# A change to a kernel

A Trainium2 kernel in raw Bass. Each change is traced through the code before it is run; then its result is given, and at the end why.

## The inputs

The reference program's inputs, by name, type and shape:

~~~text
x: float32 [4, 512, 256]
ctx_1024: float32 [4, 512, 256]
g_xattn: float32 [2]
g_ffn: float32 [2]
L0_xattn_Wq: float32 [256, 256]
L0_xattn_bq: float32 [256]
L0_xattn_Wk: float32 [256, 256]
L0_xattn_bk: float32 [256]
L0_xattn_Wv: float32 [256, 256]
L0_xattn_bv: float32 [256]
L0_xattn_Wo: float32 [256, 256]
L0_xattn_bo: float32 [256]
L0_ffn_router_w: float32 [8, 256]
L0_ffn_router_b: float32 [8]
L0_ffn_expert_weights: float32 [8, 256, 256]
L1_xattn_Wq: float32 [256, 256]
L1_xattn_bq: float32 [256]
L1_xattn_Wk: float32 [256, 256]
L1_xattn_bk: float32 [256]
L1_xattn_Wv: float32 [256, 256]
L1_xattn_bv: float32 [256]
L1_xattn_Wo: float32 [256, 256]
L1_xattn_bo: float32 [256]
L1_ffn_w1: float32 [1024, 256]
L1_ffn_w2: float32 [256, 1024]
~~~

## The kernel

This version passes the check below. Parts that the changes do not touch are left out, as marked.

~~~python
from contextlib import ExitStack
import concourse.bass as bass
from concourse import mybir
F32 = mybir.dt.float32
F32R = mybir.dt.float32r
BF16 = mybir.dt.bfloat16
U32 = mybir.dt.uint32
ALU = mybir.AluOpType
ACT = mybir.ActivationFunctionType
AX = mybir.AxisListType
RADD = bass.bass_isa.ReduceOp.add
P = 128
B, S, D = 4, 512, 256
H, DH = 16, 16
L = 2
NP = L * B
NT = S // P
NC = D // P
NE = 8
HID = 4 * D
GH = 4
NG = H // GH
# ... lines 23 to 25 left out
HALF = 64
LEAD = 6
RING = 2
LN_EPS = 1e-5
MOE_EPS = 1e-10
# ... lines 31 to 37 stand in the diff
    def __call__(self, kind, mult=1, add=0):
        return mult * self.n.get(kind, 0) + add
    def piece(self):
        return sum(self.n.get(k, 0) for k in XKINDS)
# ... lines 42 to 49 left out
def work_table():
    at = {}
    def put(p, s, *items):
# ... lines 53 to 129 stand in the diff
        p, u = G // H, G % H
        w = G + LEAD
        if 0 <= w < NP * H:
            out.append(("S", (w, half)))
        if 0 <= G < NP * H:
# ... lines 135 to 148 left out
        out += work.get(slot, [])
    return out
def walk(ops, n):
    ops.get("INIT", lambda: None)()
    for kind, args in table():
# ... lines 154 to 159 stand in the diff
            return ctx.enter_context(nc.sbuf_tensor(name, shape, dt))
        def ps(name, shape, dt=F32):
            return ctx.enter_context(nc.psum_tensor(name, shape, dt))
        def sem(name):
            return ctx.enter_context(nc.semaphore(name))
        kd = nc.dram_tensor("kd", [NP, NC, P, SLOTS, S], F32, kind="Internal").ap()
        qd = nc.dram_tensor("qd", [NP, NC, P, SLOTS, S], F32, kind="Internal").ap()
        wq = [sb(f"wq{l}", [P, NC, D]) for l in range(L)]
        wk = [sb(f"wk{l}", [P, NC, D]) for l in range(L)]
        wv = [sb(f"wv{l}", [P, NC, D]) for l in range(L)]
        wo = [sb(f"wo{l}", [P, NC, D]) for l in range(L)]
        bqc = sb("bqc", [P, L, NC])
        bkc = sb("bkc", [P, L, NC])
        bvb = sb("bvb", [P, L, D])
        bob = sb("bob", [P, L, D])
        rwt = sb("rwt", [P, NC, NE])
        rbb = sb("rbb", [P, NE])
        moe = sb("moe", [P, NC, NE * D])
        w1q = sb("w1q", [P, NC, HID], BF16)
# ... lines 179 to 183 left out
        wmean = sb("wmean", [P, 2])
        wth = sb("wth", [P, 4])
# ... lines 186 to 191 stand in the diff
        ks = sb("ks", [P, H // 2, S], F32R)
        vg = sb("vg", [P, 2, NT, H, 32])
        pt = sb("pt", [P, RING, GH, S])
# ... lines 195 to 199 left out
        on = sb("on", [P, NT, D])
        ont = sb("ont", [P, NC, S])
        xs = sb("xs", [P, B, NT, D])
        xn = sb("xn", [P, NT, D])
# ... lines 204 to 210 stand in the diff
        rt = sb("rt", [P, 5, NT, NE])
        re = sb("re", [P, NT, 2, NE])
        rsm = sb("rsm", [P, 8, NT])
        ridx = sb("ridx", [P, NT, 8], U32)
# ... lines 215 to 220 stand in the diff
        xi = sb("xi", [P, NT, D], BF16)
        xit = sb("xit", [P, NC, S], BF16)
        am = sb("am", [P, 6, NT])
        psS = ps("psS", [P, 2, S])
        psT = ps("psT", [P, 2, S])
        psO = ps("psO", [P, S])
        psA = ps("psA", [P, S])
        psX = ps("psX", [P, 2, S])
        c_k = [sem(f"c_k{l}") for l in range(L)]
        c_q = [sem(f"c_q{l}") for l in range(L)]
        c_v = [sem(f"c_v{l}") for l in range(L)]
        c_o = sem("c_o")
        c_gates = sem("c_gates")
        c_bo = sem("c_bo")
        c_rt = sem("c_rt")
        c_moe = sem("c_moe")
        c_raw = sem("c_raw")
        c_pool = sem("c_pool")
        c_tanh = sem("c_tanh")
        d_ctx = [sem(f"d_ctx{r}") for r in range(2)]
        d_x = [sem(f"d_x{b}") for b in range(B)]
# ... lines 242 to 253 left out
        pe_xt = sem("pe_xt")
# ... lines 255 to 258 left out
        pe_xb = sem("pe_xb")
        pe_f1 = sem("pe_f1")
        pe_ht = sem("pe_ht")
        pe_f2 = sem("pe_f2")
        a_exp = sem("a_exp")
# ... lines 264 to 267 left out
        a_ot = sem("a_ot")
        a_rexp = sem("a_rexp")
# ... lines 270 to 275 stand in the diff
        v_quant = sem("v_quant")
        v_max = sem("v_max")
        v_norm = sem("v_norm")
        v_vv = sem("v_vv")
        v_st = sem("v_st")
        v_op = sem("v_op")
        v_rt = sem("v_rt")
        v_me = sem("v_me")
        v_xq = sem("v_xq")
# ... lines 285 to 307 stand in the diff
            return d.rearrange("(c p) o -> p c o", p=P)
        def tokens(a, b):
            return a[b].rearrange("(t p) d -> p t d", p=P)
        block = ctx.enter_context(nc.Block())
        @block.sync
        def _(sp):
            n = Count()
            due = Due()
            def load(dst, src, sm):
                sp.dma_start(dst, src).then_inc(sm, 16)
            def init():
                load(xs[:, 0], tokens(x, 0), d_x[0])
                load(wk[0][:], weight(Wk[0]), c_k[0])
# ... lines 321 to 330 stand in the diff
                if due(pe_split, n("SPLIT")):
                    sp.wait_ge(pe_split, n("SPLIT"))
                load(ctxb[:, p % 2], weight(ctxT[p % B]), d_ctx[p % 2])
            def split(what, p, c):
                i = n("SPLIT")
                at, pr = (kd if what == "K" else qd)[p], parts[:, i % 2]
# ... lines 337 to 344 left out
            def reload(p, g):
                c, r0 = g // 2, g % 2 * GH * DH
# ... lines 347 to 358 left out
            def max_rows(g):
# ... lines 360 to 362 left out
                for k in range(MP):
                    for half in range(2):
                        row, src = HALF * half + KR + k, k * GH * NT + half * 2 * NT
                        sp.dma_start(qs[row:row + 1, 2 * g:2 * g + 2, :].bitcast(F32)
                                     .rearrange("p h (t q) -> p (h t) q", q=P),
                                     mt[src:src + 2 * NT, i % 2, :]).then_inc(d_m[i % 2], 16)
            def xout(b, t):
# ... lines 370 to 376 stand in the diff
        def _(pool):
            n = Count()
# ... lines 379 to 446 stand in the diff
                p1, p2 = (mp[:, i % 2, k * w:(k + 1) * w] for k in range(MP))
                top = mx[:, i % 2].rearrange("p a b -> p (a b)")
# ... lines 449 to 452 left out
                g.tensor_copy(p1.bitcast(F32R), top).then_inc(p_m, 1)
                if due(p_m, 2 * i + 1):
                    pool.wait_ge(p_m, 2 * i + 1)
                g.tensor_tensor(p2.bitcast(F32R), top, p1, ALU.subtract).then_inc(p_m, 1)
            def abs_all():
# ... lines 458 to 486 stand in the diff
            due = Due()
# ... lines 488 to 494 stand in the diff
                if last[b]:
                    if due(*last[b]):
                        pe.wait_ge(*last[b])
                sm, mult, add = freed[kind]
                last[b] = (sm, n(kind, mult, add))
                return psX[:, b, :]
            def init():
                if due(c_pool, POOL_ID):
                    pe.wait_ge(c_pool, POOL_ID)
            def split(what, p, c):
                l = p // B
                o = bank("SPLIT")
                if what == "Q":
                    if due(c_q[l], 32):
                        pe.wait_ge(c_q[l], 32)
                    if due(a_xt, n("XT")):
                        pe.wait_ge(a_xt, n("XT"))
                    w, src = wq[l], xnt
# ... lines 513 to 520 stand in the diff
                i.then_inc(pe_split, 1)
            def vv(p, half):
                l = p // B
                o = bank("VV")
                if due(c_v[l], 32):
                    pe.wait_ge(c_v[l], 32)
                if due(d_ctx[p % 2], 16 * (p // 2 + 1)):
                    pe.wait_ge(d_ctx[p % 2], 16 * (p // 2 + 1))
                for t in range(2):
                    for k in range(NC):
                        i = mm(o[:, t * D:(t + 1) * D], ctxb[:, p % 2, k, (2 * half + t) * P:(2 * half + t + 1) * P],
                               wv[l][:, k, :], start=k == 0, stop=k == NC - 1)
# ... lines 533 to 540 stand in the diff
            def s_pair(w, half):
                g, a, k = w // GH % NG, w % GH // 2, 2 * (w % 2) + half
                if w % GH == 0 and half == 0:
# ... lines 544 to 549 left out
                for r in range(2):
                    at = HALF * r
# ... lines 552 to 554 left out
            def t_pair(G, half):
                g, k, no = G // GH % NG, G % GH, G // GH
                if k == 0 and half == 0:
                    if due(d_m[no % 2], 64 * (no // 2 + 1)):
# ... lines 559 to 564 stand in the diff
                           qs[at:at + KR + MP, 2 * g + half, :], start=True, stop=True)
                i.then_inc(pe_t, 1)
            def pv_quad(s):
                p, g, k = s // H, s // GH % NG, s % GH
                if due(a_exp, 2 * (s + 1)):
                    pe.wait_ge(a_exp, 2 * (s + 1))
# ... lines 571 to 629 left out
            def experts(b, t, e2):
                o = bank("ME")
                if due(c_moe, 32):
                    pe.wait_ge(c_moe, 32)
                for k in range(NC):
# ... lines 635 to 666 stand in the diff
            def f2(b, t):
                o = bank("F2")
                if due(a_ht, n("F2") + 1):
                    pe.wait_ge(a_ht, n("F2") + 1)
# ... lines 671 to 677 left out
        def _(act):
# ... lines 679 to 681 left out
            def bank():
                return psX[:, n.piece() % 2, :]
            def load(dst, src, sm):
                act.dma_start(dst, src).then_inc(sm, 16)
            def init():
# ... lines 687 to 710 stand in the diff
            def split(what, p, c):
                o = bank()
                i, l = n("SPLIT"), p // B
                bias = (bkc if what == "K" else bqc)[:, l, c:c + 1]
                if due(pe_split, i + 1):
                    act.wait_ge(pe_split, i + 1)
                if due((c_k if what == "K" else c_q)[l], 32):
                    act.wait_ge((c_k if what == "K" else c_q)[l], 32)
                if due(p_split, i - 1):
                    act.wait_ge(p_split, i - 1)
                if due(d_p[i % 2], 32 * (i // 2)):
# ... lines 722 to 727 stand in the diff
                    act.wait_ge(pe_xt, n("XT") + 1)
                if due(pe_split, n("SPLIT")):
                    act.wait_ge(pe_split, n("SPLIT"))
                if due(pe_me, n("ME")):
                    act.wait_ge(pe_me, n("ME"))
                if due(pe_rt, n("RT")):
                    act.wait_ge(pe_rt, n("RT"))
                a(xnt[:, c, :], o, ACT.Copy).then_inc(a_xt, 1)
# ... lines 736 to 755 left out
            def mt_(g):
# ... lines 757 to 761 left out
                a(mt[:, i % 2, :].bitcast(F32R), psA[0:MP * GH * NT, 0:P], ACT.Copy).then_inc(a_mt, 1)
            def router():
# ... lines 764 to 785 stand in the diff
                if due(pe_ht, i + 1):
                    act.wait_ge(pe_ht, i + 1)
                if due(pe_f2, i - 1):
# ... lines 789 to 795 stand in the diff
            due = Due()
# ... lines 797 to 803 stand in the diff
                    dve.wait_ge(c_bo, 32)
                for l in range(L):
                    v.tensor_scalar(bob[:, l, :], bob[:, l, :], gt[:, l:l + 1], None, ALU.mult).then_inc(v_bob, 1)
            def stats(b, t):
                i = n("ST")
                r = i // NT % 2
                if due(d_x[b], 16):
                    dve.wait_ge(d_x[b], 16)
                if due(v_op, n("OP")):
                    dve.wait_ge(v_op, n("OP"))
                if due(v_me, n("ME", 2)):
                    dve.wait_ge(v_me, n("ME", 2))
                if due(v_st, 2 * i - 2 * NT):
                    dve.wait_ge(v_st, 2 * i - 2 * NT)
# ... lines 818 to 825 stand in the diff
                l = p // B
                if due(pe_vv, n("VV") + 1):
                    dve.wait_ge(pe_vv, n("VV") + 1)
                if due(c_pool, POOL_VG):
                    dve.wait_ge(c_pool, POOL_VG)
                if due(c_v[l], 32):
                    dve.wait_ge(c_v[l], 32)
# ... lines 833 to 838 left out
            def raw(k):
                return hh[:, 2 * k:2 * k + 2, :].rearrange("p a b -> p (a b)")
            def abs_sum(k):
# ... lines 842 to 844 left out
            def scales():
# ... lines 846 to 939 left out
            def router3():
# ... lines 941 to 978 left out
                if due(v_me, n("ME", 2)):
                    dve.wait_ge(v_me, n("ME", 2))
                v.tensor_tensor(coef[:], re[:, :, 0, :], re[:, :, 1, :], ALU.add).then_inc(v_rt, 1)
            def experts(b, t, e2):
# ... lines 983 to 990 stand in the diff
                    e = 2 * e2 + k
                    if e:
                        if due(v_me, n("ME", 2, k)):
# ... lines 994 to 1027 stand in the diff
                v.tensor_scalar(big, big, Q_EPS, None, ALU.max).then_inc(v_hq, 1)
                if due(v_hq, i + 2):
                    dve.wait_ge(v_hq, i + 2)
                v.tensor_scalar(deq, big, dqf[:, 1:2], None, ALU.mult).then_inc(v_hq, 1)
                v.reciprocal(inv, big).then_inc(v_hq, 1)
                if due(v_hq, i + 4):
                    dve.wait_ge(v_hq, i + 4)
                v.tensor_scalar(inv, inv, 127.0, None, ALU.mult).then_inc(v_hq, 1)
            def f2(b, t):
# ... lines 1037 to 1049 stand in the diff
    import numpy as np
    import concourse.bacc as bacc
    from concourse.bass_utils import run_bass_kernel_spmd
# ... lines 1053 to 1067 left out
    ctxT = arg("ctxT", np.asarray(inputs["ctx_1024"]).transpose(0, 2, 1))
    gx, gf = arg("g_xattn", inputs["g_xattn"]), arg("g_ffn", inputs["g_ffn"])
    wq, bq, wk, bk = both("Wq", True), both("bq", True), both("Wk", True), both("bk", True)
    wv, bv, wo, bo = both("Wv", True), both("bv", False), both("Wo", True), both("bo", False)
    rw = arg("router_w", np.asarray(inputs["L0_ffn_router_w"]).T)
    rb = arg("router_b", inputs["L0_ffn_router_b"])
    ew = arg("experts", np.asarray(inputs["L0_ffn_expert_weights"]).transpose(1, 0, 2).reshape(D, NE * D))
    w1 = arg("w1", np.asarray(inputs["L1_ffn_w1"]).T)
    w2 = arg("w2", np.asarray(inputs["L1_ffn_w2"]).T)
# ... lines 1077 to 1080 left out
~~~

## The check

Each version is built for the chip and then run in the instruction-level simulator with its race detector on. The run must end, and the outputs must be finite and agree with the reference within bounds. A version can fail by a data race, a semaphore race, a deadlock, NaN or inf, wrong values, a read of memory that it has not written, or a refusal by the build. The simulator fills memory that was never written with NaN and refuses most reads of bytes that still belong to an earlier tile. The race detector takes semaphore waits and drains, with what follows from them, as order. Queue order serves between TensorE's matmuls and transposes, except in the row-tile case below; on another engine it does not order a compute instruction's write after an earlier compute instruction's read, whatever the distance. It also counts as data races, when nothing orders them, two engines on one PSUM bank and 32-partition quadrant, reads included; two matmuls from different row tiles of one tiling mode into one bank and quadrant; and two Pool instructions in which different Q7 cores both read or both write the same 16 partitions, the cores being counted from each operand's start partition. A wait on an engine's compute instruction covers its earlier compute instructions. Most reads of SBUF or PSUM bytes last written under another tensor's name are refused, padding included.

## Change 1, to the kernel above

~~~diff
--- before.py
+++ after.py
@@ -31,7 +31,7 @@
 Q_EPS = 1e-5
 MAGIC = 12582912.0
 SCALE = DH ** -0.5
-XKINDS = ("SPLIT", "VV", "XT", "OT", "OP", "RT", "ME", "XB", "F1", "HT", "F2")
+XKINDS = ("SPLIT", "VV", "XT", "OT", "OP", "RT", "ME", "XB", "HT", "F2")
 class Count:
     def __init__(self):
         self.n = {}
@@ -53,77 +53,102 @@
         at.setdefault(2 * H * p + s, []).extend(items)
     def st(p, s, b, *tiles):
         put(p, s, *[("ST", (b, t)) for t in tiles])
+    def pair(p, s, kind, *args, step=1):
+        for c in range(NC):
+            put(p, s + c * step, (kind, (*args, c)))
+    lead = -1
+    put(lead, 20, ("SPLIT", ("K", 0, 1)))
+    put(lead, 21, ("SPLIT", ("Q", 0, 1)))
+    pair(lead, 22, "VV", 0)
+    for t in range(NT):
+        st(lead, 20 + t, 1, t)
+        st(lead, 24 + t, 2, t)
+        st(0, t, 3, t)
+    put(lead, 22, ("LD", ("bo",)), ("BOB", ()))
+    put(lead, 23, ("LN", (1, 0, NT)), ("LD", ("raw",)))
+    put(lead, 24, ("LD", ("k1",)), ("BIAS", (0, 0)))
+    put(lead, 27, ("LN", (2, 0, NT)), ("LD", ("x3",)))
+    put(lead, 26, ("RELOAD", (0, 2)))
+    put(lead, 27, ("RELOAD", (0, 3)), ("BIAS", (1, 0)))
+    pair(lead, 24, "XT")
+    pair(lead, 26, "SPLIT", "Q", 1)
+    pair(lead, 28, "XT")
+    pair(lead, 30, "SPLIT", "Q", 2)
+    pair(0, 0, "SPLIT", "K", 1, step=2)
+    pair(0, 1, "VV", 1, step=2)
+    put(0, 3, ("LN", (3, 0, NT)), ("LD", ("o",)))
+    put(0, 4, ("BIAS", (2, 0)))
+    pair(0, 5, "XT")
+    pair(0, 7, "SPLIT", "Q", 3)
+    put(0, 8, ("LD", ("rt",)), ("BIAS", (3, 0)))
+    pair(0, 10, "SPLIT", "K", 4)
+    put(0, 12, ("CTX", (2,)), ("LD", ("moe",)))
+    pair(0, 13, "SPLIT", "K", 5)
+    put(0, 15, ("CTX", (3,)), ("LD", ("v1",)), ("LD", ("q1",)))
+    pair(0, 17, "SPLIT", "K", 2, step=2)
+    pair(0, 21, "SPLIT", "K", 3, step=2)
+    put(0, 9, ("ABS", (0,)))
+    put(0, 12, ("ABS", (1,)))
+    put(0, 15, ("ABSALL", ()))
+    put(0, 20, ("SCALES", ()))
     for k in range(2):
-        put(-1, 20 + k, ("VV", (0, k)))
-    for t in range(NT):
-        st(-1, 22 + t, 1, t)
-        st(-1, 28 + t, 2, t)
-        st(0, 4 + t, 3, t)
-    put(-1, 25, ("LN", (1, 0)))
-    put(-1, 31, ("LN", (2, 0)))
-    put(0, 8, ("LN", (3, 0)))
-    for p, s, q, b in ((-1, 27, 29, 1), (0, 2, 4, 2), (0, 11, 13, 3)):
-        for c in range(NC):
-            put(p, s + c, ("XT", (c,)))
-            put(p, q + c, ("SPLIT", ("Q", b, c)))
-    put(0, 1, ("SPLIT", ("K", 1, 0)))
-    put(0, 9, ("SPLIT", ("K", 1, 1)))
-    put(0, 6, ("VV", (1, 0)))
-    put(0, 7, ("VV", (1, 1)))
-    for k in range(2):
-        put(0, 16 + 2 * k, ("ABS", (k,)))
         for i in range(2):
-            put(0, 24 + 4 * k + 2 * i, ("QUANT", (k, i)))
-    put(0, 19, ("ABSALL", ()))
-    put(0, 22, ("SCALES", ()))
-    for p in range(1, NP + 1):
+            put(0, 22 + 4 * k + 2 * i, ("QUANT", (k, i)))
+    for p in range(1, NP):
         l, b = (p - 1) // B, (p - 1) % B
         if p < NP - 1:
-            put(p, 1, ("SPLIT", ("K", p + 1, 0)))
             put(p, 2, ("VV", (p + 1, 0)))
-            put(p, 9, ("VV", (p + 1, 1)))
-            put(p, 15 if l == 0 else 13, ("SPLIT", ("K", p + 1, 1)))
-            if p < NP - 2:
+            put(p, 14 if l == 0 else 11, ("VV", (p + 1, 1)))
+            if p + 1 >= B + 2:
+                put(p, 0, ("SPLIT", ("K", p + 1, 0)))
+                put(p, 12, ("SPLIT", ("K", p + 1, 1)))
+            if 2 <= p < NP - 2:
                 put(p, 4, ("CTX", (p + 2,)))
         if 2 <= p <= B + 1:
             st(p, 0, p - 2, NT - 1)
-            put(p, 0, ("LN", (p - 2, 1)))
-            for c in range(NC):
-                put(p, 3 + c, ("XT", (c,)))
-                put(p, 10 + c, ("SPLIT", ("Q", B + p - 2, c)))
-        for c in range(NC):
-            put(p, 5 + c, ("OT", (c,)))
-            put(p, 7 + c, ("OP", (l, b, c)))
-        st(p, 8, b, 0, 1)
-        st(p, 9, b, 2, 3)
-        put(p, 9, ("LN", (b, None)))
+            put(p, 0, ("LN", (p - 2, 0, NT)))
+            pair(p, 3, "XT")
+            pair(p, 9, "SPLIT", "Q", B + p - 2)
+            put(p, 20, ("BIAS", (p - 2, 1)))
+        pair(p, 5, "OT")
+        pair(p, 7, "OP", l, b)
+        st(p, 7, b, 0, 1)
+        st(p, 8, b, 2, 3)
+        put(p, 8, ("LN", (b, 0, NT)))
         if l == 0:
-            put(p, 12, ("XT", (0,)))
-            put(p, 13, ("XT", (1,)))
-            put(p, 14, ("RT", ()), ("R1", ()))
-            put(p, 15, ("R2", ()))
-            put(p, 16, ("R3", ()))
+            pair(p, 11, "XT")
+            put(p, 13, ("RT", ()), ("R1", ()))
+            put(p, 14, ("R2", ()))
+            put(p, 15, ("R3", ()))
             for k in range(NT * NE // 2):
                 put(p, 16 + k, ("ME", (b, k // (NE // 2), k % (NE // 2))))
             for t in range(NT - 1):
                 st(p, 20 + 4 * t, b, t)
         else:
-            put(p, 12, ("XQ", ()))
-            put(p, 15, ("XB", ()))
-            put(p, 16, *[("F1", (t, k)) for t in range(NT) for k in range(HID // S)])
+            put(p, 11, ("XQ", (0, NT)))
+            put(p, 13, ("XB", (0, NT)))
+            put(p, 14, *[("F1", (t,)) for t in range(NT)])
             for t in range(NT):
-                put(p, 17 + 2 * t, ("HQ", (t,)))
-                put(p, 19 + 2 * t, ("HT", (t,)))
-                put(p, 20 + 2 * t, ("F2", (b, t)))
-                put(p, 21 + 2 * t, ("XOUT", (b, t)))
-    put(0, 3, ("CTX", (2,)))
+                put(p, 15 + 3 * t, ("HQ", (t,)))
+                put(p, 17 + 3 * t, ("HT", (t,)))
+                put(p, 18 + 3 * t, ("F2", (b, t)))
+                put(p, 19 + 3 * t, ("XOUT", (b, t)))
+    b = B - 1
+    put(NP, 1, ("GELU", ()))
+    pair(NP, 3, "OT")
+    put(NP, 4, ("OP", (1, b, 0)), ("ST", (b, 0)), ("ST", (b, 1)), ("LN", (b, 0, 2)))
+    put(NP, 4, ("OP", (1, b, 1)), ("ST", (b, 2)), ("ST", (b, 3)), ("LN", (b, 2, 4)))
+    put(NP, 5, ("XQ", (0, 2)), ("XB", (0, 2)), ("XQ", (2, 4)), ("F1", (0,)), ("F1", (1,)), ("XB", (2, 4)))
+    put(NP, 6, ("HQ", (0,)), ("F1", (2,)), ("HQ", (1,)), ("F1", (3,)), ("HT", (0,)), ("HQ", (2,)), ("F2", (b, 0)))
+    put(NP, 7, ("HT", (1,)), ("XOUT", (b, 0)), ("HQ", (3,)), ("F2", (b, 1)), ("XOUT", (b, 1)))
+    for t in (2, 3):
+        put(NP, 8, ("HT", (t,)), ("F2", (b, t)), ("XOUT", (b, t)))
     return at
 def table():
-    out = [("ST", (0, t)) for t in range(NT)] + [("LN", (0, 0))]
-    out += [("SPLIT", ("K", 0, c)) for c in range(NC)]
+    out = [("ST", (0, t)) for t in range(NT)] + [("SPLIT", ("K", 0, 0)), ("LN", (0, 0, NT)), ("LD", ("x1",))]
     out += [("XT", (c,)) for c in range(NC)]
-    out += [("SPLIT", ("Q", 0, c)) for c in range(NC)]
-    out += [("RELOAD", (0, g)) for g in range(NG)]
+    out += [("SPLIT", ("Q", 0, 0)), ("RELOAD", (0, 0)), ("RELOAD", (0, 1))]
+    out += [("LD", ("v0",)), ("LD", ("ctx1",)), ("LD", ("x2",))]
     work = work_table()
     for slot in range(-2 * LEAD, 2 * H * (NP + 1)):
         G, half = slot // 2, slot % 2
@@ -154,6 +179,8 @@
         if kind in ops:
             ops[kind](*args)
         n.n[kind] = n.n.get(kind, 0) + 1
+        if kind in ("LN", "XQ", "XB"):
+            n.n[kind + " tiles"] = n.n.get(kind + " tiles", 0) + args[-1] - args[-2]
 def build(nc, x, ctxT, g_xattn, g_ffn, Wq, bq, Wk, bk, Wv, bv, Wo, bo, rw, rb, ew, w1, w2, out):
     with ExitStack() as ctx:
         def sb(name, shape, dt=F32):
@@ -186,6 +213,7 @@
         dqf = sb("dqf", [P, 2])
         identf = sb("identf", [P, P])
         identb = sb("identb", [P, P], BF16)
+        negm = sb("negm", [P, 1])
         halfs = sb("halfs", [P, NT])
         iota8 = sb("iota8", [P, NE])
         qs = sb("qs", [P, H // 2, S], F32R)
@@ -204,7 +232,7 @@
         xnt = sb("xnt", [P, NC, S])
         st = sb("st", [P, NT, 6])
         mv = sb("mv", [P, 2, NT, 2])
-        lnw = sb("lnw", [P, 4, NT])
+        lnw = sb("lnw", [P, 2, 6, NT])
         ctxb = sb("ctxb", [P, 2, NC, S])
         qf = sb("qf", [P, 2, S])
         parts = sb("parts", [P, 2, 2, S])
@@ -215,6 +243,7 @@
         ridf = sb("ridf", [P, NT, 2])
         rw2 = sb("rw2", [P, NT, 2])
         coef = sb("coef", [P, NT, NE])
+        junk = sb("junk", [P, 1])
         hh = sb("hh", [P, NT, HID])
         hq = sb("hq", [P, 2, HID], BF16)
         hqt = sb("hqt", [P, 2, HID // P, P], BF16)
@@ -270,6 +299,10 @@
         a_xb = sem("a_xb")
         a_f1 = sem("a_f1")
         a_ht = sem("a_ht")
+        a_xn = sem("a_xn")
+        a_xi = sem("a_xi")
+        a_hq = sem("a_hq")
+        a_junk = sem("a_junk")
         v_bob = sem("v_bob")
         v_abs = sem("v_abs")
         v_scale = sem("v_scale")
@@ -285,23 +318,24 @@
         v_hq = sem("v_hq")
         v_f2 = sem("v_f2")
         p_m = sem("p_m")
+        p_ln = sem("p_ln")
         p_split = sem("p_split")
-        p_ln = sem("p_ln")
-        p_xn = sem("p_xn")
         p_xb = sem("p_xb")
         p_sum = sem("p_sum")
         p_xq = sem("p_xq")
         p_hq = sem("p_hq")
         R1_OPS, R2_OPS, R3_OPS = 3, 11, 13
         RT_OPS = R1_OPS + R2_OPS + R3_OPS
-        LN_OPS = 6
+        LN_OPS = 8
         XQ_OPS = 5
         HQ_OPS = 5
-        POOL_KS, POOL_ID, POOL_VG, POOL_ALL = 1, 3, 5, 8
+        POOL_ID, POOL_KS, POOL_HALFS, POOL_VG, POOL_ALL = 2, 3, 5, 6, 9
         split_no = {}
         for kind, args in table():
             if kind == "SPLIT":
                 split_no[args] = len(split_no)
+        def ctx_of(p):
+            return p - B if p in (B, B + 1) else p
         def rows(v, w):
             return v.rearrange("(a n) -> a n", a=1).to_broadcast([P, w])
         def weight(d):
@@ -321,10 +355,37 @@
                 load(bkc[:, 0, :], bk[0], c_k[0])
                 load(wq[0][:], weight(Wq[0]), c_q[0])
                 load(bqc[:, 0, :], bq[0], c_q[0])
-                load(xs[:, 1], tokens(x, 1), d_x[1])
-                load(ctxb[:, 1], weight(ctxT[1]), d_ctx[1])
-                load(xs[:, 2], tokens(x, 2), d_x[2])
-                load(xs[:, 3], tokens(x, 3), d_x[3])
+            def later(what):
+                if what in ("x1", "x2", "x3"):
+                    b = int(what[1])
+                    load(xs[:, b], tokens(x, b), d_x[b])
+                elif what == "ctx1":
+                    load(ctxb[:, 1], weight(ctxT[1]), d_ctx[1])
+                elif what in ("v0", "v1"):
+                    l = int(what[1])
+                    load(wv[l][:], weight(Wv[l]), c_v[l])
+                    load(bvb[:, l, :], rows(bv[l], D), c_v[l])
+                elif what == "k1":
+                    load(wk[1][:], weight(Wk[1]), c_k[1])
+                    load(bkc[:, 1, :], bk[1], c_k[1])
+                elif what == "q1":
+                    load(wq[1][:], weight(Wq[1]), c_q[1])
+                    load(bqc[:, 1, :], bq[1], c_q[1])
+                elif what == "bo":
+                    for l in range(L):
+                        load(bob[:, l, :], rows(bo[l], D), c_bo)
+                elif what == "o":
+                    for l in range(L):
+                        load(wo[l][:], weight(Wo[l]), c_o)
+                elif what == "rt":
+                    load(rwt[:], weight(rw), c_rt)
+                    load(rbb[:], rows(rb, NE), c_rt)
+                elif what == "moe":
+                    for c in range(NC):
+                        load(moe[:, c, :], ew[c * P:(c + 1) * P, :], c_moe)
+                else:
+                    load(hh[:, 0:2, :], weight(w1), c_raw)
+                    load(hh[:, 2:4, :].rearrange("p a (b o) -> p (a b) o", o=D), weight(w2), c_raw)
             def ctx_load(p):
                 if due(pe_vv, n("VV")):
                     sp.wait_ge(pe_vv, n("VV"))
@@ -370,7 +431,8 @@
                 if due(v_f2, n("F2")):
                     sp.wait_ge(v_f2, n("F2"))
                 sp.dma_start(out[b, t * P:(t + 1) * P, :], xs[:, b, t, :]).then_inc(d_out, 16)
-            walk({"INIT": init, "CTX": ctx_load, "SPLIT": split, "RELOAD": reload, "MT": max_rows, "XOUT": xout}, n)
+            walk({"INIT": init, "LD": later, "CTX": ctx_load, "SPLIT": split, "RELOAD": reload, "MT": max_rows,
+                  "XOUT": xout}, n)
             if due(d_out, 16 * n("XOUT")):
                 sp.wait_ge(d_out, 16 * n("XOUT"))
         @block.gpsimd
@@ -379,68 +441,68 @@
             due = Due()
             g = nc.gpsimd
             def init():
-                g.memset(ks[:].bitcast(F32), -1.0).then_inc(c_pool, 1)
                 g.memset(identf[:], 0.0).then_inc(c_pool, 1)
-                if due(c_pool, 2):
-                    pool.wait_ge(c_pool, 2)
+                if due(c_pool, 1):
+                    pool.wait_ge(c_pool, 1)
                 g.affine_select(out=identf[:], in_=identf[:], compare_op=ALU.not_equal, fill=1.0, base=0,
                                 pattern=[[-1, P]], channel_multiplier=1).then_inc(c_pool, 1)
+                g.memset(ks[:].bitcast(F32), -1.0).then_inc(c_pool, 1)
+                g.memset(negm[:], -MAGIC).then_inc(c_pool, 1)
                 g.memset(halfs[:], -0.5).then_inc(c_pool, 1)
                 g.memset(vg[:], 1.0).then_inc(c_pool, 1)
                 g.memset(identb[:], 0.0).then_inc(c_pool, 1)
-                if due(c_pool, 6):
-                    pool.wait_ge(c_pool, 6)
+                if due(c_pool, 7):
+                    pool.wait_ge(c_pool, 7)
                 g.affine_select(out=identb[:], in_=identb[:], compare_op=ALU.not_equal, fill=1.0, base=0,
                                 pattern=[[-1, P]], channel_multiplier=1).then_inc(c_pool, 1)
                 g.iota(iota8[:], pattern=[[1, NE]], base=0, channel_multiplier=0,
                        allow_small_or_imprecise_dtypes=True).then_inc(c_pool, 1)
-                if due(c_pool, POOL_ALL):
-                    pool.wait_ge(c_pool, POOL_ALL)
             def split(what, p, c):
                 i = n("SPLIT")
                 if due(a_split, 2 * (i + 1)):
                     pool.wait_ge(a_split, 2 * (i + 1))
                 g.tensor_tensor(parts[:, i % 2, 1, :].bitcast(F32R), qf[:, i % 2, :], parts[:, i % 2, 0, :],
                                 ALU.subtract).then_inc(p_split, 1)
-            def ln(b, bias):
-                i = n("LN")
-                if due(v_st, 2 * NT * (i + 1)):
-                    pool.wait_ge(v_st, 2 * NT * (i + 1))
-                ve, r0, t0, r1 = (lnw[:, k, :] for k in range(4))
-                if due(p_xn, NT * i):
-                    pool.wait_ge(p_xn, NT * i)
-                g.tensor_scalar(ve, mv[:, i % 2, :, 1], LN_EPS, None, ALU.add).then_inc(p_ln, 1)
-                if due(p_ln, LN_OPS * i + 1):
-                    pool.wait_ge(p_ln, LN_OPS * i + 1)
-                g.tensor_tensor(r0, ve, halfs[:], ALU.pow).then_inc(p_ln, 1)
-                if due(p_ln, LN_OPS * i + 2):
-                    pool.wait_ge(p_ln, LN_OPS * i + 2)
-                g.tensor_tensor(t0, r0, r0, ALU.mult).then_inc(p_ln, 1)
-                if due(p_ln, LN_OPS * i + 3):
-                    pool.wait_ge(p_ln, LN_OPS * i + 3)
-                g.tensor_tensor(t0, t0, ve, ALU.mult).then_inc(p_ln, 1)
-                if due(p_ln, LN_OPS * i + 4):
-                    pool.wait_ge(p_ln, LN_OPS * i + 4)
-                g.tensor_scalar(t0, t0, -0.5, 1.5, ALU.mult, ALU.add).then_inc(p_ln, 1)
-                if due(p_ln, LN_OPS * i + 5):
-                    pool.wait_ge(p_ln, LN_OPS * i + 5)
-                g.tensor_tensor(r1, r0, t0, ALU.mult).then_inc(p_ln, 1)
-                if due(p_ln, LN_OPS * i + 6):
-                    pool.wait_ge(p_ln, LN_OPS * i + 6)
-                if due(pe_xt, n("XT")):
-                    pool.wait_ge(pe_xt, n("XT"))
-                if due(p_xq, (NT + 1) * n("XQ")):
-                    pool.wait_ge(p_xq, (NT + 1) * n("XQ"))
-                for t in range(NT):
-                    g.tensor_scalar(xn[:, t, :], xs[:, b, t, :], mv[:, i % 2, t, 0:1], lnw[:, 3, t:t + 1], ALU.subtract,
-                                    ALU.mult).then_inc(p_xn, 1)
-                if bias is not None:
-                    if due(p_xn, NT * (i + 1)):
-                        pool.wait_ge(p_xn, NT * (i + 1))
-                    if due(v_bob, L):
-                        pool.wait_ge(v_bob, L)
-                    g.tensor_tensor(xs[:, b], xs[:, b], bob[:, bias:bias + 1, :].to_broadcast([P, NT, D]), ALU.add
-                                    ).then_inc(p_xb, 1)
+            def ln(b, t0, t1):
+                i = (n("ST") - 1) // NT % 2
+                k = n("LN", LN_OPS)
+                mean, var = mv[:, i, t0:t1, 0], mv[:, i, t0:t1, 1]
+                r0, t, minus, r1, nb, ve = (lnw[:, i, q, t0:t1] for q in range(6))
+                if due(v_st, 2 * n("ST")):
+                    pool.wait_ge(v_st, 2 * n("ST"))
+                if due(c_pool, POOL_HALFS):
+                    pool.wait_ge(c_pool, POOL_HALFS)
+                if due(a_xn, n("LN tiles") - NT):
+                    pool.wait_ge(a_xn, n("LN tiles") - NT)
+                g.tensor_scalar(ve, var, LN_EPS, None, ALU.add).then_inc(p_ln, 1)
+                if due(p_ln, k + 1):
+                    pool.wait_ge(p_ln, k + 1)
+                g.tensor_tensor(r0, ve, halfs[:, t0:t1], ALU.pow).then_inc(p_ln, 1)
+                if due(p_ln, k + 2):
+                    pool.wait_ge(p_ln, k + 2)
+                g.tensor_tensor(t, r0, r0, ALU.mult).then_inc(p_ln, 1)
+                if due(p_ln, k + 3):
+                    pool.wait_ge(p_ln, k + 3)
+                g.tensor_tensor(t, t, ve, ALU.mult).then_inc(p_ln, 1)
+                if due(p_ln, k + 4):
+                    pool.wait_ge(p_ln, k + 4)
+                g.tensor_scalar(t, t, -0.5, 1.5, ALU.mult, ALU.add).then_inc(p_ln, 1)
+                g.tensor_scalar(minus, mean, -1.0, None, ALU.mult).then_inc(p_ln, 1)
+                if due(p_ln, k + 5):
+                    pool.wait_ge(p_ln, k + 5)
+                g.tensor_tensor(r1, r0, t, ALU.mult).then_inc(p_ln, 1)
+                if due(p_ln, k + 7):
+                    pool.wait_ge(p_ln, k + 7)
+                g.tensor_tensor(nb, minus, r1, ALU.mult).then_inc(p_ln, 1)
+            def bias(b, l):
+                if due(v_bob, L):
+                    pool.wait_ge(v_bob, L)
+                if due(v_me, n("ME", 2)):
+                    pool.wait_ge(v_me, n("ME", 2))
+                if due(a_xn, n("LN tiles")):
+                    pool.wait_ge(a_xn, n("LN tiles"))
+                g.tensor_tensor(xs[:, b], xs[:, b], bob[:, l:l + 1, :].to_broadcast([P, NT, D]), ALU.add
+                                ).then_inc(p_xb, 1)
             def m():
                 i = n("M")
                 w = GH * NT
@@ -458,29 +520,17 @@
                 if due(v_abs, 2):
                     pool.wait_ge(v_abs, 2)
                 g.partition_all_reduce(wtot[:], wsum[:], P, RADD).then_inc(p_sum, 1)
-            def xq():
-                i = n("XQ")
-                if due(v_xq, XQ_OPS * (i + 1)):
-                    pool.wait_ge(v_xq, XQ_OPS * (i + 1))
-                for t in range(NT):
+            def xq(t0, t1):
+                if due(v_xq, n("XQ", XQ_OPS, XQ_OPS)):
+                    pool.wait_ge(v_xq, n("XQ", XQ_OPS, XQ_OPS))
+                for t in range(t0, t1):
                     g.tensor_scalar(xn[:, t, :], xn[:, t, :], am[:, 1, t:t + 1], MAGIC, ALU.mult, ALU.add
                                     ).then_inc(p_xq, 1)
-                if due(p_xq, (NT + 1) * i + NT):
-                    pool.wait_ge(p_xq, (NT + 1) * i + NT)
-                if due(pe_xb, n("XB")):
-                    pool.wait_ge(pe_xb, n("XB"))
-                g.tensor_scalar(xi[:], xn[:], MAGIC, None, ALU.subtract).then_inc(p_xq, 1)
             def hquant(t):
-                i = n("HQ")
-                if due(v_hq, HQ_OPS * (i + 1)):
-                    pool.wait_ge(v_hq, HQ_OPS * (i + 1))
+                if due(v_hq, n("HQ", HQ_OPS, HQ_OPS)):
+                    pool.wait_ge(v_hq, n("HQ", HQ_OPS, HQ_OPS))
                 g.tensor_scalar(hh[:, t, :], hh[:, t, :], am[:, 5, t:t + 1], MAGIC, ALU.mult, ALU.add).then_inc(p_hq, 1)
-                if due(p_hq, 2 * i + 1):
-                    pool.wait_ge(p_hq, 2 * i + 1)
-                if due(pe_ht, i - 1):
-                    pool.wait_ge(pe_ht, i - 1)
-                g.tensor_scalar(hq[:, i % 2, :], hh[:, t, :], MAGIC, None, ALU.subtract).then_inc(p_hq, 1)
-            walk({"INIT": init, "SPLIT": split, "LN": ln, "M": m, "ABSALL": abs_all, "XQ": xq, "HQ": hquant}, n)
+            walk({"INIT": init, "SPLIT": split, "LN": ln, "BIAS": bias, "M": m, "ABSALL": abs_all, "XQ": xq, "HQ": hquant}, n)
         @block.tensor
         def _(pe):
             n = Count()
@@ -488,7 +538,7 @@
             mm = nc.tensor.matmul
             freed = {"SPLIT": (a_split, 2, 2), "VV": (v_vv, 1, 1), "XT": (a_xt, 1, 1), "OT": (a_ot, 1, 1),
                      "OP": (v_op, 1, 1), "RT": (v_rt, RT_OPS, 1), "ME": (v_me, 2, 2), "XB": (a_xb, 1, 1),
-                     "F1": (a_f1, 1, 1), "HT": (a_ht, 1, 1), "F2": (v_f2, 1, 1)}
+                     "HT": (a_ht, 1, 1), "F2": (v_f2, 1, 1)}
             last = [None, None]
             def bank(kind):
                 b = n.piece() % 2
@@ -513,8 +563,8 @@
                 else:
                     if due(c_k[l], 32):
                         pe.wait_ge(c_k[l], 32)
-                    if due(d_ctx[p % 2], 16 * (p // 2 + 1)):
-                        pe.wait_ge(d_ctx[p % 2], 16 * (p // 2 + 1))
+                    if due(d_ctx[p % 2], 16 * (ctx_of(p) // 2 + 1)):
+                        pe.wait_ge(d_ctx[p % 2], 16 * (ctx_of(p) // 2 + 1))
                     w, src = wk[l], ctxb[:, p % 2]
                 for k in range(NC):
                     i = mm(o, w[:, k, c * P:(c + 1) * P], src[:, k, :], start=k == 0, stop=k == NC - 1)
@@ -533,8 +583,8 @@
                 i.then_inc(pe_vv, 1)
             def xt(c):
                 o = bank("XT")
-                if due(p_xn, n("LN", NT)):
-                    pe.wait_ge(p_xn, n("LN", NT))
+                if due(a_xn, n("LN tiles")):
+                    pe.wait_ge(a_xn, n("LN tiles"))
                 for t in range(NT):
                     i = nc.tensor.transpose(o[:, t * P:(t + 1) * P], xn[:, t, c * P:(c + 1) * P], identf[:])
                 i.then_inc(pe_xt, 1)
@@ -559,6 +609,8 @@
                         pe.wait_ge(d_m[no % 2], 64 * (no // 2 + 1))
                 if due(a_exp, n("T")):
                     pe.wait_ge(a_exp, n("T"))
+                if due(a_f1, n("F1")):
+                    pe.wait_ge(a_f1, n("F1"))
                 for r in range(2):
                     at = HALF * r
                     i = mm(psT[:, r, :], ks[at:at + KR + MP, 2 * g + half, k * P:(k + 1) * P],
@@ -635,32 +687,46 @@
                     i = mm(o, xnt[:, k, t * P:(t + 1) * P], moe[:, k, e2 * S:(e2 + 1) * S],
                            start=k == 0, stop=k == NC - 1)
                 i.then_inc(pe_me, 1)
-            def xb():
+            def xb(t0, t1):
                 o = bank("XB").bitcast(BF16)
+                w = (t1 - t0) * P
                 if due(c_pool, POOL_ALL):
                     pe.wait_ge(c_pool, POOL_ALL)
-                if due(p_xq, (NT + 1) * n("XQ")):
-                    pe.wait_ge(p_xq, (NT + 1) * n("XQ"))
+                if due(a_xi, n("XB") + 1):
+                    pe.wait_ge(a_xi, n("XB") + 1)
                 for c in range(NC):
-                    for t in range(NT):
-                        i = nc.tensor.transpose(o[:, c * S + t * P:c * S + (t + 1) * P], xi[:, t, c * P:(c + 1) * P],
-                                                identb[:])
+                    for t in range(t0, t1):
+                        at = c * w + (t - t0) * P
+                        i = nc.tensor.transpose(o[:, at:at + P], xi[:, t, c * P:(c + 1) * P], identb[:])
                 i.then_inc(pe_xb, 1)
-            def f1(t, half):
-                o = bank("F1")
+            def f1(t):
+                i = n("F1")
+                if t % 2 == 0:
+                    for b in range(2):
+                        if due(*last[b]):
+                            pe.wait_ge(*last[b])
+                        last[b] = (a_f1, i + 1)
+                    o = psX
+                else:
+                    if due(a_exp, n("T")):
+                        pe.wait_ge(a_exp, n("T"))
+                    if due(a_f1, i - 1):
+                        pe.wait_ge(a_f1, i - 1)
+                    o = psT
                 if due(a_xb, n("XB")):
                     pe.wait_ge(a_xb, n("XB"))
                 if due(v_quant, 8):
                     pe.wait_ge(v_quant, 8)
-                for k in range(NC):
-                    i = mm(o, xit[:, k, t * P:(t + 1) * P], w1q[:, k, half * S:(half + 1) * S],
-                           start=k == 0, stop=k == NC - 1)
-                i.then_inc(pe_f1, 1)
+                for half in range(2):
+                    for k in range(NC):
+                        m = mm(o[:, half, :], xit[:, k, t * P:(t + 1) * P], w1q[:, k, half * S:(half + 1) * S],
+                               start=k == 0, stop=k == NC - 1)
+                m.then_inc(pe_f1, 1)
             def ht(t):
                 i = n("HT")
                 o = bank("HT").bitcast(BF16)
-                if due(p_hq, 2 * (i + 1)):
-                    pe.wait_ge(p_hq, 2 * (i + 1))
+                if due(a_hq, i + 1):
+                    pe.wait_ge(a_hq, i + 1)
                 for k in range(HID // P):
                     m = nc.tensor.transpose(o[:, k * P:(k + 1) * P], hq[:, i % 2, k * P:(k + 1) * P], identb[:])
                 m.then_inc(pe_ht, 1)
@@ -687,24 +753,6 @@
                 load(ctxb[:, 0], weight(ctxT[0]), d_ctx[0])
                 load(gate[:, 0:2], rows(g_xattn, 2), c_gates)
                 load(gate[:, 2:4], rows(g_ffn, 2), c_gates)
-                load(bob[:, 0, :], rows(bo[0], D), c_bo)
-                load(bob[:, 1, :], rows(bo[1], D), c_bo)
-                load(wv[0][:], weight(Wv[0]), c_v[0])
-                load(bvb[:, 0, :], rows(bv[0], D), c_v[0])
-                for l in range(L):
-                    load(wo[l][:], weight(Wo[l]), c_o)
-                load(rwt[:], weight(rw), c_rt)
-                load(rbb[:], rows(rb, NE), c_rt)
-                load(hh[:, 0:2, :], weight(w1), c_raw)
-                load(hh[:, 2:4, :].rearrange("p a (b o) -> p (a b) o", o=D), weight(w2), c_raw)
-                for c in range(NC):
-                    load(moe[:, c, :], ew[c * P:(c + 1) * P, :], c_moe)
-                load(wk[1][:], weight(Wk[1]), c_k[1])
-                load(bkc[:, 1, :], bk[1], c_k[1])
-                load(wq[1][:], weight(Wq[1]), c_q[1])
-                load(bqc[:, 1, :], bq[1], c_q[1])
-                load(wv[1][:], weight(Wv[1]), c_v[1])
-                load(bvb[:, 1, :], rows(bv[1], D), c_v[1])
                 if due(c_gates, 32):
                     act.wait_ge(c_gates, 32)
                 a(gt[:], gate[:], ACT.Tanh).then_inc(c_tanh, 1)
@@ -722,6 +770,15 @@
                     act.wait_ge(d_p[i % 2], 32 * (i // 2))
                 a(qf[:, i % 2, :], o, ACT.Identity, bias=bias).then_inc(a_split, 1)
                 a(parts[:, i % 2, 0, :].bitcast(F32R), o, ACT.Identity, bias=bias).then_inc(a_split, 1)
+            def ln(b, t0, t1):
+                i = (n("ST") - 1) // NT
+                if due(p_ln, n("LN", LN_OPS, LN_OPS)):
+                    act.wait_ge(p_ln, n("LN", LN_OPS, LN_OPS))
+                if due(pe_xt, n("XT")):
+                    act.wait_ge(pe_xt, n("XT"))
+                for t in range(t0, t1):
+                    a(xn[:, t, :], xs[:, b, t, :], ACT.Identity, bias=lnw[:, i % 2, 4, t:t + 1],
+                      scale=lnw[:, i % 2, 3, t:t + 1]).then_inc(a_xn, 1)
             def xt(c):
                 o = bank()
                 if due(pe_xt, n("XT") + 1):
@@ -764,22 +821,43 @@
                 if due(v_rt, n("R1", RT_OPS) + R1_OPS):
                     act.wait_ge(v_rt, n("R1", RT_OPS) + R1_OPS)
                 a(rt[:, 2], rt[:, 1], ACT.Exp).then_inc(a_rexp, 1)
-            def xb():
-                o = bank().bitcast(BF16)
+            def xq(t0, t1):
+                if due(c_pool, POOL_ALL):
+                    act.wait_ge(c_pool, POOL_ALL)
+                if due(p_xq, n("XQ tiles") + t1 - t0):
+                    act.wait_ge(p_xq, n("XQ tiles") + t1 - t0)
+                if due(pe_xb, n("XB")):
+                    act.wait_ge(pe_xb, n("XB"))
+                a(xi[:, t0:t1, :], xn[:, t0:t1, :], ACT.Identity, bias=negm[:]).then_inc(a_xi, 1)
+            def xb(t0, t1):
+                w = t1 - t0
+                o = bank().bitcast(BF16)[:, 0:NC * w * P]
                 if due(pe_xb, n("XB") + 1):
                     act.wait_ge(pe_xb, n("XB") + 1)
-                if due(pe_f1, n("F1")):
-                    act.wait_ge(pe_f1, n("F1"))
-                a(xit[:].rearrange("p c t -> p (c t)"), o, ACT.Copy).then_inc(a_xb, 1)
-            def f1(t, half):
-                o = bank()
+                if t0 == 0:
+                    if due(pe_f1, n("F1")):
+                        act.wait_ge(pe_f1, n("F1"))
+                a(xit[:, :, t0 * P:t1 * P], o.rearrange("p (c t) -> p c t", c=NC), ACT.Copy).then_inc(a_xb, 1)
+            def f1(t):
                 if due(pe_f1, n("F1") + 1):
                     act.wait_ge(pe_f1, n("F1") + 1)
-                if due(p_hq, n("HQ", 2)):
-                    act.wait_ge(p_hq, n("HQ", 2))
+                if due(a_hq, n("HQ")):
+                    act.wait_ge(a_hq, n("HQ"))
                 if due(v_quant, 8):
                     act.wait_ge(v_quant, 8)
-                a(hh[:, t, half * S:(half + 1) * S], o, ACT.Gelu, scale=am[:, 2, t:t + 1]).then_inc(a_f1, 1)
+                a(hh[:, t, :], (psX if t % 2 == 0 else psT)[:].rearrange("p a b -> p (a b)"), ACT.Gelu,
+                  scale=am[:, 2, t:t + 1]).then_inc(a_f1, 1)
+            def hquant(t):
+                i = n("HQ")
+                if due(p_hq, i + 1):
+                    act.wait_ge(p_hq, i + 1)
+                if due(pe_ht, i - 1):
+                    act.wait_ge(pe_ht, i - 1)
+                a(hq[:, i % 2, :], hh[:, t, :], ACT.Identity, bias=negm[:]).then_inc(a_hq, 1)
+            def gelu_table():
+                if due(c_pool, POOL_ALL):
+                    act.wait_ge(c_pool, POOL_ALL)
+                a(junk[:], negm[:], ACT.Gelu).then_inc(a_junk, 1)
             def ht(t):
                 o = bank().bitcast(BF16)
                 i = n("HT")
@@ -789,7 +867,7 @@
                     act.wait_ge(pe_f2, i - 1)
                 a(hqt[:, i % 2].rearrange("p k t -> p (k t)"), o, ACT.Copy).then_inc(a_ht, 1)
             walk({"INIT": init, "SPLIT": split, "XT": xt, "T": exps, "OE": oe, "MT": mt_, "OT": ot, "R1": router,
-                  "XB": xb, "F1": f1, "HT": ht}, n)
+                  "LN": ln, "XQ": xq, "XB": xb, "F1": f1, "HQ": hquant, "HT": ht, "GELU": gelu_table}, n)
         @block.vector
         def _(dve):
             n = Count()
@@ -797,7 +875,7 @@
             v = nc.vector
             def bank():
                 return psX[:, n.piece() % 2, :]
-            def init():
+            def scale_bo():
                 if due(c_tanh, 1):
                     dve.wait_ge(c_tanh, 1)
                 if due(c_bo, 32):
@@ -818,8 +896,8 @@
                 v.bn_stats(st[:, t, :], xs[:, b, t, :]).then_inc(v_st, 1)
                 if due(v_st, 2 * i + 1):
                     dve.wait_ge(v_st, 2 * i + 1)
-                if due(p_xn, NT * (i // NT - 1)):
-                    dve.wait_ge(p_xn, NT * (i // NT - 1))
+                if due(p_ln, LN_OPS * (i // NT - 1)):
+                    dve.wait_ge(p_ln, LN_OPS * (i // NT - 1))
                 v.bn_aggr(mv[:, r, t, :], st[:, t, :]).then_inc(v_st, 1)
             def vv(p, half):
                 o = bank()
@@ -983,8 +1061,8 @@
                 o = bank()
                 if due(pe_me, n("ME") + 1):
                     dve.wait_ge(pe_me, n("ME") + 1)
-                if due(p_xn, n("LN", NT)):
-                    dve.wait_ge(p_xn, n("LN", NT))
+                if due(a_xn, n("LN tiles")):
+                    dve.wait_ge(a_xn, n("LN tiles"))
                 if due(v_rt, n("R3", RT_OPS)):
                     dve.wait_ge(v_rt, n("R3", RT_OPS))
                 for k in range(2):
@@ -994,34 +1072,33 @@
                             dve.wait_ge(v_me, n("ME", 2, k))
                     v.scalar_tensor_tensor(out=xs[:, b, t, :], in0=o[:, k * D:(k + 1) * D], scalar=coef[:, t, e:e + 1],
                                            in1=xs[:, b, t, :], op0=ALU.mult, op1=ALU.add).then_inc(v_me, 1)
-            def xq():
+            def xq(t0, t1):
                 i = n("XQ", XQ_OPS)
-                if due(p_xn, n("LN", NT)):
-                    dve.wait_ge(p_xn, n("LN", NT))
+                top, inv, deq = (am[:, k, t0:t1] for k in range(3))
+                if due(a_xn, n("LN tiles", 1, t1 - NT)):
+                    dve.wait_ge(a_xn, n("LN tiles", 1, t1 - NT))
                 if due(a_f1, n("F1")):
                     dve.wait_ge(a_f1, n("F1"))
                 if due(v_scale, 5):
                     dve.wait_ge(v_scale, 5)
-                v.tensor_reduce(am[:, 0, :], xn[:], AX.X, ALU.max, apply_absolute_value=True).then_inc(v_xq, 1)
+                v.tensor_reduce(top, xn[:, t0:t1, :], AX.X, ALU.max, apply_absolute_value=True).then_inc(v_xq, 1)
                 if due(v_xq, i + 1):
                     dve.wait_ge(v_xq, i + 1)
-                v.tensor_scalar(am[:, 0, :], am[:, 0, :], Q_EPS, None, ALU.max).then_inc(v_xq, 1)
+                v.tensor_scalar(top, top, Q_EPS, None, ALU.max).then_inc(v_xq, 1)
                 if due(v_xq, i + 2):
                     dve.wait_ge(v_xq, i + 2)
-                v.tensor_scalar(am[:, 2, :], am[:, 0, :], dqf[:, 0:1], None, ALU.mult).then_inc(v_xq, 1)
-                v.reciprocal(am[:, 1, :], am[:, 0, :]).then_inc(v_xq, 1)
+                v.tensor_scalar(deq, top, dqf[:, 0:1], None, ALU.mult).then_inc(v_xq, 1)
+                v.reciprocal(inv, top).then_inc(v_xq, 1)
                 if due(v_xq, i + 4):
                     dve.wait_ge(v_xq, i + 4)
-                v.tensor_scalar(am[:, 1, :], am[:, 1, :], 127.0, None, ALU.mult).then_inc(v_xq, 1)
+                v.tensor_scalar(inv, inv, 127.0, None, ALU.mult).then_inc(v_xq, 1)
             def hquant(t):
                 i = n("HQ", HQ_OPS)
                 big, inv, deq = am[:, 4, t:t + 1], am[:, 5, t:t + 1], am[:, 3, t:t + 1]
-                if due(a_f1, n("F1", 1, 2 * t + 2 - 2 * NT)):
-                    dve.wait_ge(a_f1, n("F1", 1, 2 * t + 2 - 2 * NT))
+                if due(a_f1, n("HQ") + 1):
+                    dve.wait_ge(a_f1, n("HQ") + 1)
                 if due(v_f2, n("F2")):
                     dve.wait_ge(v_f2, n("F2"))
-                if due(p_hq, n("HQ", 2, -2 * (NT - 1))):
-                    dve.wait_ge(p_hq, n("HQ", 2, -2 * (NT - 1)))
                 v.tensor_reduce(big, hh[:, t, :], AX.X, ALU.max, apply_absolute_value=True).then_inc(v_hq, 1)
                 if due(v_hq, i + 1):
                     dve.wait_ge(v_hq, i + 1)
@@ -1037,13 +1114,13 @@
                 o = bank()
                 if due(pe_f2, n("F2") + 1):
                     dve.wait_ge(pe_f2, n("F2") + 1)
-                if due(p_xn, n("LN", NT)):
-                    dve.wait_ge(p_xn, n("LN", NT))
+                if due(a_xn, n("LN tiles")):
+                    dve.wait_ge(a_xn, n("LN tiles"))
                 if due(v_hq, n("HQ", HQ_OPS)):
                     dve.wait_ge(v_hq, n("HQ", HQ_OPS))
                 v.scalar_tensor_tensor(out=xs[:, b, t, :], in0=o[:, 0:D], scalar=am[:, 3, t:t + 1],
                                        in1=xs[:, b, t, :], op0=ALU.mult, op1=ALU.add).then_inc(v_f2, 1)
-            walk({"INIT": init, "ST": stats, "VV": vv, "ABS": abs_sum, "SCALES": scales, "QUANT": quant, "S": maxima,
+            walk({"BOB": scale_bo, "ST": stats, "VV": vv, "ABS": abs_sum, "SCALES": scales, "QUANT": quant, "S": maxima,
                   "NT": norm, "OP": op, "R1": router1, "R2": router2, "R3": router3, "ME": experts, "XQ": xq,
                   "HQ": hquant, "F2": f2}, n)
 def kernel(**inputs):
~~~

### Trace

1. Hunks in order.
- `XKINDS` drops `F1`.
- The schedule is rewritten: `LD`, `BIAS`, `BOB` and `GELU` are new, and `LN`, `XQ` and `XB` take tile ranges.
- `walk` counts tiles.
- New `negm` and `junk`; `lnw` grows to 2x6xNT.
- Semaphores `a_xn`, `a_xi`, `a_hq` and `a_junk` come; `p_xn` goes. `LN_OPS` is 8 and the `POOL_*` values move.
- SP gets late loads.
- Pool `init` is reordered, `ln` gives scale and bias, `bias` is separate, and the MAGIC subtraction leaves Pool.
- PE: `ctx_of`, `xt`, `t_pair`, `xb` and `f1` (now psX or psT).
- ACT: `ln`, `xq`, `xb`, `f1`, `hquant`, `gelu_table`.
- DVE: the waits of `stats`, `experts`, `xq`, `hquant` and `f2`.

2. Pool constants. The increments run: identf memset 1, select 2, ks 3, negm 4, halfs 5, vg 6, identb 7, select 8, iota 9. This gives `POOL_ID` 2, `POOL_KS` 3, `POOL_HALFS` 5, `POOL_VG` 6, `POOL_ALL` 9. The identb select waits 7. `negm` is read on ACT after `POOL_ALL`, and `halfs` after `POOL_HALFS`.

3. LN index. `i = (n("ST") - 1) // NT % 2`. LN(0) sees 4 ST, i=0. At lead 23 ST(1,3) was put before LN, so the count is 8, i=1. Lead 27: 12, i=0. Slot 0,3: 16, i=1. Pair 1 slot 8: 20, i=0. Pair 2 slot 0: 24, i=1. In pair NP the counts are 4k+2 and 4k+4, and both give k. DVE writes `mv` with `i // NT % 2`, the same half.

4. LN chain on Pool. ve (1), r0 (2), t (3, 4, 5), minus (6), wait k+5, r1 (7), wait k+7, nb (8). r1 needs op 5; nb needs 6 and 7. ACT waits `n("LN", 8, 8)` and reads rows 3 (r1) and 4 (nb), giving x*r1 - mean*r1, as intended. The Trainium skill's ScalarE page allows both operands as `[128,1]` pointers.

5. Can `lnw` or `mv` be overwritten too early? Group g on Pool waits `a_xn` at 4g-4, so group g-2 is read, and its Pool ops are complete through `p_ln`. The second NP half waits 4k-2, which exceeds 4(k-1). DVE waits `p_ln` at 8(g-1), the LN of group g-2. Both hold.

6. `xn` on ACT. `ln` waits `pe_xt`. After a quantised pair, the earlier ACT read in `xq` is a same-engine write-after-read, which queue order does not cover. ACT `xb` waits `pe_xb`, and PE waited `a_xi` before it, so the read is ordered. DVE's reduction comes before Pool's rewrite by `v_xq`, and that before `a_xi` by `p_xq`.

7. `xs`. BIAS waits `a_xn` for all earlier LN tiles and `v_me`; the DVE stats reads are covered by the LN wait on `v_st`. BIAS(b,1) at (b+2, 20) follows LN(b) at slot 0, and OP(1,b) comes at pair b+5. ME and F2 wait `a_xn`. The order of `p_xb` increments is unchanged (0..3 layer 0, then 0..3 layer 1). OP's wait on it is left out.

8. Contexts. ctxb[0] holds ctx0 for K4 at 0,10 and 0,11; CTX(2) at 0,12 waits `pe_split` and `pe_vv`. K5 at 0,13 and 0,14 reads ctx1 before CTX(3) at 0,15. `ctx_of(4)=0` waits 16 and `ctx_of(5)=1` waits 16. K2 at 17 follows CTX(2), K3 at 21 follows CTX(3). CTX(4) at pair 2 follows VV(2) at 1,2 and 1,14. K6 at 5,0 waits 64 on d_ctx[0]: loads 0, 2, 4, 6, the last issued at 4,4. K7 likewise. Each SPLIT key appears once: K0..K7, Q0..Q7, both chunks; VV0..7 too.

9. `xnt` lifetimes. XT(0) first, then Q(0,0,0), with Q(0,0,1) at lead 21. XT at 24 waits `pe_split`. Q1 at 26 and 27, XT at 28; Q2 at 30 and 31, XT at 0,5; Q3 at 0,7. In pairs 2 to 5: XT 3, Q 9, XT 11, RT 13, and ME to 31. ACT `xt` waits on all of these.

10. F1 in PSUM. Even t waits both `last[b]` and sets both to `(a_f1, i + 1)`. A following piece in either bank waits for the Gelu. Odd t waits `a_exp` at n("T") and `a_f1` at i-1; for i=3 that is F1 number 1, the previous psT user. `t_pair` waits `a_f1` at n("F1"). So psT has no open pair, row tiles included. Parity is the same on every engine, since F1 left `XKINDS` for all. Each matmul stays in one bank; the ACT read spans two banks, which the Trainium skill's errata page says trn2 allows.

11. `hh`, `hq`, `am`. F1 on ACT waits `a_hq` at n("HQ"), which follows Pool and DVE. DVE HQ number j waits `a_f1` at j+1, the matching F1. The removed `p_hq` wait: am[:,5,t] was last read by Pool for HQ four earlier, and `v_f2` at n("F2") reaches it through PE, `a_ht`, `pe_ht`, `a_hq`. hq ring: HQ i waits `pe_ht` at i-1, i.e. HT i-2. In NP, HQ(2) follows HT(0) and HQ(3) follows HT(1); HT(2) needs F2(0), already placed.

12. Split XQ/XB in NP. DVE waits tiles minus 2, then all. `p_xq` waits tiles+2 each. PE XB number m waits `a_xi` at m+1. XQ(2,4) waits for the XB before it. xit columns 256..511 are rewritten after XB(0,2) waited all earlier `pe_f1`; F1(0) and F1(1) read columns below 256. F1(2) comes after XB(2,4) and waits `a_xb`. Transposed output is 2x2x128 = 512 bf16, inside the bank.

13. Loads against waits. x1, v0, ctx1 and x2 are in the prologue; bo before BOB at lead 22; k1 at 24 before K4; o at 0,3; rt at 0,8; moe at 0,12; v1 and q1 at 0,15 before pairs 3 and 2; x3 at lead 27 before ST(3,0) at 0,0. Each count is two loads for 32. No wait points forward in the table.

14. NP tail. OT moves to 3 and 4, with OP(.,0) after OT(1) in slot 4. Is the last head normalised in the table by then? The placement of NT and OE stands in left-out lines, so it stays open. LN(b,0,2) after OP(.,0) assumes OP covers two token tiles, which the 512-column bank and `ST` order suit.

15. `RELOAD (0,2)` and `(0,3)` at lead 26 and 27 follow chunk-1 splits at 20 and 21; S for group 2 starts at slot 4. They keep their order.

16. Weighing: no printed line opens a race, cycle or unwritten read. The riskiest new access is odd F1 in psT, closed by `pe.wait_ge(a_f1, n("F1"))` in `t_pair` and `pe.wait_ge(a_exp, n("T"))` in `f1`. The remaining doubt is the unseen NP timing. The forecast is a pass.

Verdict before the run: it passes the check (chance of passing: 79 in 100).

### Result

The version passed the check. It also gave the right result on a Trainium2 chip.

## Why change 1 passed

A near version failed with a data race:

~~~text
RaceCondition: Single-core race (core 0)
WRITE(mv) without proper synchronization with prior op READ(mv) which is Pool instruction #36, but this WRITE is only synchronized with Pool instructions through #34.
Prior Instruction I-619 :  PL TensorScalarPtr wait:S[v_st]>=22 out=[dt.float32@lnw_set+20:[[48, 128], [1, 4]]] in=[dt.float32@mv_set+1:[[16, 128], [2, 4]], 0.00001] op0=AluOpType.add reverse0=False op1=AluOpType.bypass reverse1=False apply_transpose=False is_tensor_scalar_addr=False is_scalar_tensor_tensor=False is_tensor_tensor_scan=False negate_second_output=False  update:S[p_ln]++1
[cut]
~~~

From that version to this one:

~~~diff
--- before.py
+++ after.py
@@ -68,5 +68,5 @@
     put(lead, 23, ("LN", (1, 0, NT)), ("LD", ("raw",)))
     put(lead, 24, ("LD", ("k1",)), ("BIAS", (0, 0)))
-    put(lead, 26, ("LN", (2, 0, NT)), ("LD", ("x3",)))
+    put(lead, 27, ("LN", (2, 0, NT)), ("LD", ("x3",)))
     put(lead, 26, ("RELOAD", (0, 2)))
     put(lead, 27, ("RELOAD", (0, 3)), ("BIAS", (1, 0)))
~~~

The easiest break is `LN` of batch 2 against the stats that fill its half of `mv`. `st(lead, 24 + t, 2, t)` puts the four `ST` at lead slots 24 to 27. `put(lead, 27, ("LN", (2, 0, NT)), ...)` stands later in `work_table`, so in slot 27 `ST` (2,3) precedes `LN`. There `n("ST")` is 12, and Pool waits `v_st` at 24 before it reads half 0.

In the near version `LN` stood at 26. `n("ST")` was 11, so Pool waited for 22, the `wait:S[v_st]>=22` of the message. The half was still (11 - 1) // 4 % 2 = 0, so it read `mv_set+1` with four tiles, the last not yet refilled. `ST` (2,3) came afterwards. Its `bn_aggr` into half 0, tile 3 waits only for `LN_OPS * (i // NT - 1)`, with i = 11 that is 8: the first `LN`, not this one. Hence the write to `mv` is unordered with Pool's read. The message prints only the Pool read; that the write is this `bn_aggr` is likely.

The rule is the checker's, shown by the message: two engines' accesses to the same bytes, at least one of them a write, need a wait between them. The stats wait protects two groups back, so it holds only if each `LN` follows all `ST` whose tiles it reads. Slot 27 restores that. Whether the near version fails on a chip was not run.

The trace in hindsight. The forecast was right. Step 3 decided it, with "Lead 27: 12, i=0", and step 5 added the waits two groups back.

Two steps are false in part. Step 9 says "In pairs 2 to 5: XT 3, Q 9, XT 11, RT 13, ME to 31"; pair 5 has l = (5 - 1) // 4 = 1, so it has `XQ` at 11 and no second `XT`, `RT` or `ME`. Step 13 says "Each count is two loads for 32"; each `d_x` and the `ctx1` load use one `load`, and the waits for them are 16.

Steps 7 and 14 rested on left-out lines: `OP`'s wait on `p_xb`, and where `NT` and `OE` stand against the earlier `OT`. The pass settles both for this schedule.

To carry over. When a schedule table moves a consumer whose wait is a running count such as `n("ST")`, count the producers placed before it, within the same slot too, and check that they fill every tile it reads, since the producer's guard may reach only two groups back.
